# A change to a kernel

A Trainium2 kernel in raw Bass. Each change is traced through the code before it is run; then its result is given, and at the end why.

## The inputs

From the reference program:

~~~python
kernel_name = 'mk_conv_seq_d1_conv_nhwc256_a1ae2d'
~~~

The reference program's inputs, by name, type and shape:

~~~text
x: float32 [8, 80, 80, 256]
L0_conv_decay_h: float32 [8, 80, 80]
L0_conv_decay_w: float32 [8, 80, 80]
L0_conv_qkv_w: float32 [256, 768]
L0_conv_qkv_b: float32 [768]
L0_conv_proj_w: float32 [256, 256]
L0_conv_proj_b: float32 [256]
L0_conv_ln1_g: float32 [256]
L0_conv_ln1_b: float32 [256]
L0_conv_ln2_g: float32 [256]
L0_conv_ln2_b: float32 [256]
L0_conv_ffn_w1: float32 [256, 512]
L0_conv_ffn_b1: float32 [512]
L0_conv_ffn_w2: float32 [512, 256]
L0_conv_ffn_b2: float32 [256]
L0_conv_gamma: float32 [256]
~~~

## The kernel

This version passes the check below. Parts that the changes do not touch are left out, as marked.

~~~python
from contextlib import ExitStack
import concourse.bass as bass
from concourse import mybir
ALU = mybir.AluOpType
ACT = mybir.ActivationFunctionType
F32 = mybir.dt.float32
F32R = mybir.dt.float32r
I32 = mybir.dt.int32
ds = bass.ds
P = 128
HEADS = 8
EPS = 1e-5
RSQRT_SEED = float(0x5F3759DF)
NEWTON_STEPS = 3
def shifted(unit, k):
    half, par = unit
    return half + (par + k) // 2, (par + k) % 2
def index(unit):
    return 2 * unit[0] + unit[1]
def one_slot(slot, s, count):
    slot((s // 2, s % 2), lambda k: 0 <= s + k < count)
def run_slots(eng, slot, count, back, ahead, start=None, stop=None):
    start = -ahead if start is None else start
    stop = count + back if stop is None else stop
    first = max(back + back % 2, start + start % 2)
    last = (count - ahead) // 2 * 2
    for s in range(start, first):
        one_slot(slot, s, count)
    with eng.Fori(first // 2, last // 2) as half:
        for par in range(2):
            slot((half, par), lambda k: True)
    for s in range(last, stop):
        one_slot(slot, s, count)
def run_images(eng, image, images):
    with eng.Fori(0, images - 1) as b:
        image(b, True)
    image(images - 1, False)
def build(nc, x, decay_h, decay_w, qkv_w, qkv_b, proj_w, proj_b, ln1_g, ln1_b, ln2_g, ln2_b,
          ffn_w1, ffn_b1, ffn_w2, ffn_b2, gamma, v_rows, out):
    B, H, W, C = x.shape
    assert H == W and C == 2 * P and H % 8 == 0
    N = H * W
    KC = C // P
    HD = C // HEADS
    HG = HEADS // KC
    FF = ffn_w1.shape[1]
    KF = FF // P
    T = 2
    STRIP = T * P
    STRIPS = N // STRIP
    LINES = 4
    CH = LINES * W
    CHUNKS = H // LINES
    ROWS, COLS = 1, 0
    COMBOS = [(g, d) for g in range(KC) for d in (ROWS, COLS)]
    CHUNKS_IMG = len(COMBOS) * CHUNKS
    assert N % STRIP == 0 and CHUNKS % 2 == 0 and HD == 32
    with ExitStack() as ctx:
        def sb(name, shape, dt=F32):
            return ctx.enter_context(nc.sbuf_tensor(name, shape, dt))
        def sem(name):
            return ctx.enter_context(nc.semaphore(name))
        img = sb("img", [P, 3 * KC - 1, N])
        ret, q_img, k_img = img[:, 0:KC], img[:, KC - 1:2 * KC - 1], img[:, 2 * KC - 1:3 * KC - 1]
        def strip_buffers(region, n):
            w = 2 * T * C
            return [region[:, i * w:(i + 1) * w].rearrange("p (u t c) -> p u t c", u=2, t=T) for i in range(n)]
        x_first, norm_first, v_stage = strip_buffers(img[:, 0], 3)
        x_second, norm_second, x_mid, y_stage = strip_buffers(k_img[:, 0], 4)
        act_f = k_img[:, 0, 8 * T * C:8 * T * C + KF * STRIP].rearrange("p (k n) -> p k n", k=KF)
        w_qkv = sb("w_qkv", [P, 2, KC, 3 * C], F32R)
        w_proj = sb("w_proj", [P, 2, KC, C], F32R)
        w_up = sb("w_up", [P, 2, KC, FF], F32R)
        w_down = sb("w_down", [P, 2, KF, C], F32R)
        h_t = sb("h_t", [P, 2, 2, KC, STRIP], F32R)
        ret_t = sb("ret_t", [P, 2, KC, STRIP], F32R)
        act_t = sb("act_t", [P, 2, KF, STRIP], F32R)
        decay = sb("decay", [H, 2, KC, HG * H])
        ident = sb("ident", [P, P])
        v_bias = sb("v_bias", [P, C])
        proj_bias = sb("proj_bias", [P, C])
        down_bias = sb("down_bias", [P, C])
        qk_bias = sb("qk_bias", [P, 2 * KC])
        up_bias = sb("up_bias", [P, KF])
        q_blocks = sb("q_blocks", [P, 2, HG, CH])
        k_chunk = sb("k_chunk", [P, 2, CH])
        v_chunk = sb("v_chunk", [H, 2, LINES, P])
        probs = sb("probs", [H, LINES, HG * H])
        bn = sb("bn", [P, 2, T, 6])
        mean_var = sb("mean_var", [P, 2, T, 2])
        var_eps = sb("var_eps", [P, 2, T])
        neg_half = sb("neg_half", [P, 2, T])
        rstd = sb("rstd", [P, 2, T])
        newton = sb("newton", [P, 2, T])
        shift = sb("shift", [P, 2, T])
        bank = [ctx.enter_context(nc.psum_tensor(f"bank{i}", [P, 512], F32)) for i in range(8)]
        t_bank = bank[0:2]
        q_bank, k_bank, v_bank = (bank[2], bank[4]), (bank[3], bank[5]), bank[6:8]
        proj_bank, up_bank, down_bank = bank[6:8], bank[2:4], bank[4:6]
        s_bank, o_bank = bank[0:4], bank[4:6]
        w_in, dw_in = sem("w_in"), sem("dw_in")
        ident_clear, ident_done = sem("ident_clear"), sem("ident_done")
        setup_v, setup_pe, setup_ready = sem("setup_v"), sem("setup_pe"), sem("setup_ready")
        setup_link = sem("setup_link")
        xa_in = [sem(f"xa_in{u}") for u in range(2)]
        xc_in = [sem(f"xc_in{u}") for u in range(2)]
        bn_done, mv_done, ve_done = sem("bn_done"), sem("mv_done"), sem("ve_done")
        bn_seen = sem("bn_seen")
        newton_step, shift_done = sem("newton_step"), sem("shift_done")
        norm1_done, norm2_done, t_done, hi_done, lo_done = sem("norm1_done"), sem("norm2_done"), sem("t_done"), sem("hi_done"), sem("lo_done")
        q_done, k_done, v_done = sem("q_done"), sem("k_done"), sem("v_done")
        qk_stored, v_copied, v_staged = sem("qk_stored"), sem("v_copied"), sem("v_staged")
        v_out = [sem(f"v_out{u}") for u in range(2)]
        v_in = [sem(f"v_in{u}") for u in range(2)]
        chunk_ready, scores_done, probs_done = sem("chunk_ready"), sem("scores_done"), sem("probs_done")
        pv_done, o_taken = sem("pv_done"), sem("o_taken")
        xb_done, ret_hi, ret_lo, proj_done = sem("xb_done"), sem("ret_hi"), sem("ret_lo"), sem("proj_done")
        mid_done, base_done = sem("mid_done"), sem("base_done")
        up_done, gelu_done, act_hi = sem("up_done"), sem("gelu_done"), sem("act_hi")
        act_lo = [sem(f"act_lo{u}") for u in range(2)]
        down_done, final_done = sem("down_done"), sem("final_done")
        y_out = [sem(f"y_out{u}") for u in range(2)]
        def strip_no(b, s):
            return b * STRIPS + index(s)
        def ln_no(b, phase, s):
            return b * 2 * STRIPS + phase * STRIPS + index(s)
        def chunk_no(b, m, c):
            return b * CHUNKS_IMG + m * CHUNKS + index(c)
        def landed(b, s):
            return (b * ((STRIPS + 1 - s[1]) // 2) + s[0] + 1) * 16
        def all_landed(b, par):
            return (b + 1) * ((STRIPS + 1 - par) // 2) * 16
# ... lines 133 to 135 left out
        def dram_strip(view, b, s):
            return view[ds(strip_no(b, s), 1)].rearrange("s p t c -> p (s t) c")
        def tokens(img, s):
            return img[:, :, ds(index(s) * STRIP, STRIP)]
        def lines(img, g, d, c):
            if d:
                return img[:, g, ds(index(c) * CH, CH)].rearrange("p (l n) -> p l n", l=LINES)
            return img[:, g].rearrange("p (h w) -> p w h", w=W)[:, ds(index(c) * LINES, LINES)]
        raw_q = q_img.rearrange("p k n -> p (k n)")
        at = [0]
        def staging(rows, n):
            at[0] += n
            return raw_q[:rows, at[0] - n:at[0]]
# ... lines 149 to 156 left out
        g1, b1, g2, b2 = (staging(P, KC) for _ in range(4))
        raw_qk_bias, raw_up_bias = staging(P, 2 * KC), staging(P, KF)
        def low_act(eng, b, s, half):
            ks = slice(half * KF // 2, (half + 1) * KF // 2)
            eng.wait_ge(act_hi, 2 * strip_no(b, s) + half + 1)
            eng.tensor_tensor(act_t[:, 1, ks], act_f[:, ks], act_t[:, 0, ks].bitcast(F32),
                              ALU.subtract).then_inc(act_lo[half], 1)
        block = ctx.enter_context(nc.Block())
        @block.sync
        def _(sp):
            def by_chunk(v, k):
                return v.rearrange("(k p) -> p k", k=k)
            for dst, src in ((raw_qkv, qkv_w.rearrange("(k p) n -> p k n", p=P)),
                             (raw_proj, proj_w.rearrange("(k p) n -> p k n", p=P)),
# ... lines 171 to 179 left out
                             (gamma_row, gamma.partition_broadcast(P))):
                sp.dma_start(dst, src, allow_slow_non_contiguous=True).then_inc(w_in, 16)
            for d, src in enumerate((decay_h, decay_w)):
                sp.dma_start(raw_decay[:, d], src.rearrange("e q k -> q e k")).then_inc(dw_in, 16)
            def load_first(b, s, inside):
                if inside(2):
                    sp.wait_ge(norm1_done, strip_no(b, shifted(s, 2)) + 1)
                u = shifted(s, 4)
                sp.dma_start(x_first[:, u[1]], dram_strip(x_tok, b, u)).then_inc(xa_in[u[1]], 16)
            def image(b, more):
                def load_v(m, c):
                    g, d = COMBOS[m]
                    v_img = v_rows[ds(b, 1), :, :, g * P:(g + 1) * P].rearrange("b h w c -> (b h) w c")
                    span = ds(index(c) * LINES, LINES)
                    src = v_img[span].rearrange("l p c -> p l c") if d == ROWS else v_img[:, span]
                    sp.dma_start(v_chunk[:, c[1]], src).then_inc(v_in[c[1]], 16)
                def stage_v(s, inside):
                    if inside(4):
                        load_first(b, s, inside)
                    if inside(0) and not inside(1):
                        sp.wait_ge(v_out[0], landed(b, (1, 0)))
                        sp.wait_ge(v_out[1], landed(b, (0, 1)))
                        for c in range(2):
                            load_v(0, (0, c))
                    if inside(0):
                        sp.wait_ge(v_staged, strip_no(b, s) + 1)
                        sp.dma_start(dram_strip(v_tok, b, s), v_stage[:, s[1]]).then_inc(v_out[s[1]], 16)
                run_slots(sp, stage_v, STRIPS, 0, 4, start=0)
                for u in range(2):
                    sp.wait_ge(v_out[u], all_landed(b, u))
                for m in range(len(COMBOS)):
                    def slot(c, inside, m=m):
                        if inside(0) and (m or inside(-2)):
                            sp.wait_ge(pv_done, (chunk_no(b, m, c) - 1) * LINES)
                            load_v(m, c)
                    run_slots(sp, slot, CHUNKS, 4, 0)
                    if m == KC:
                        sp.wait_ge(chunk_ready, b * CHUNKS_IMG + 2 * CHUNKS)
                        for u in range(2):
                            sp.dma_start(x_second[:, u], dram_strip(x_tok, b, (0, u))).then_inc(xc_in[u], 16)
                def second_pass(s, inside):
                    if inside(2) and inside(0):
                        sp.wait_ge(mid_done, strip_no(b, s) + 1)
                        u = shifted(s, 2)
                        sp.dma_start(x_second[:, u[1]], dram_strip(x_tok, b, u)).then_inc(xc_in[u[1]], 16)
                    if inside(-2):
                        u = shifted(s, -2)
                        sp.wait_ge(final_done, strip_no(b, u) + 1)
                        sp.dma_start(dram_strip(y_tok, b, u), y_stage[:, u[1]]).then_inc(y_out[u[1]], 16)
                def next_image(slots):
                    for i in slots:
                        one_slot(lambda s, inside: load_first(b + 1, s, inside), i, STRIPS)
                run_slots(sp, second_pass, STRIPS, 2, 2, stop=STRIPS - 1)
                if more:
                    sp.wait_ge(ret_lo, (b + 1) * STRIPS)
                    next_image((-4, -3))
                one_slot(second_pass, STRIPS - 1, STRIPS)
                one_slot(second_pass, STRIPS, STRIPS)
                if more:
                    next_image((-2, -1))
                one_slot(second_pass, STRIPS + 1, STRIPS)
# ... lines 241 to 243 left out
            for u in range(2):
                sp.wait_ge(y_out[u], all_landed(B - 1, u))
        @block.gpsimd
        def _(pool):
            pool.memset(ident[:, :], 0.0).then_inc(ident_clear, 1)
            pool.wait_ge(ident_clear, 1)
            pool.affine_select(out=ident[:, :], in_=ident[:, :], compare_op=ALU.not_equal, fill=1.0,
                               base=0, pattern=[[-1, P]], channel_multiplier=1).then_inc(ident_done, 1)
            def add_row(dst, src, row):
                return pool.tensor_tensor(dst, src, row[:, :].unsqueeze(1).broadcast_to([P, T, C]), ALU.add)
            pool.wait_ge(setup_ready, 1)
            def image(b, more):
                def first_pass(s, inside):
                    pool.wait_ge(v_copied, strip_no(b, s) + 1)
                    add_row(v_stage[:, s[1]], v_stage[:, s[1]], v_bias).then_inc(v_staged, 1)
                run_slots(pool, first_pass, STRIPS, 0, 0)
                def second_pass(s, inside):
                    if inside(1):
                        u = shifted(s, 1)
                        pool.wait_ge(xc_in[u[1]], landed(b, u))
                        add_row(x_second[:, u[1]], x_second[:, u[1]], proj_bias).then_inc(xb_done, 1)
                        pool.wait_ge(ret_hi, strip_no(b, u) + 1)
                        pool.tensor_tensor(ret_t[:, 1], tokens(ret, u), ret_t[:, 0].bitcast(F32),
                                           ALU.subtract).then_inc(ret_lo, 1)
                    if inside(-1):
                        low_act(pool, b, shifted(s, -1), 0)
                    if inside(0):
                        pool.wait_ge(mid_done, strip_no(b, s) + 1)
                        if inside(-2):
                            pool.wait_ge(y_out[s[1]], landed(b, s) - 16)
                        add_row(y_stage[:, s[1]], x_mid[:, s[1]], down_bias).then_inc(base_done, 1)
                run_slots(pool, second_pass, STRIPS, 2, 1)
            run_images(pool, image, B)
        @block.tensor
        def _(pe):
# ... lines 279 to 297 left out
            def transposes(par, x_norm):
                for k in range(KC):
                    for t in range(T):
                        last = pe.transpose(t_bank[par][:, k * STRIP + t * P:k * STRIP + (t + 1) * P],
                                            x_norm[:, par, t, k * P:(k + 1) * P], ident[:, :])
                last.then_inc(t_done, 1)
            def split_product(o, left, right, chunks):
                terms = [(k, a, c) for k in range(chunks) for a, c in ((0, 0), (0, 1), (1, 0))]
                for i, (k, a, c) in enumerate(terms):
                    last = pe.matmul(o, left(a, k), right(c, k), start=(i == 0), stop=(i == len(terms) - 1))
                return last
            def first_pass(b, s, inside):
                if inside(1):
                    u = shifted(s, 1)
                    pe.wait_ge(norm1_done, strip_no(b, u) + 1)
                    transposes(u[1], norm_first)
                if inside(0):
                    pe.wait_ge(lo_done, ln_no(b, 0, s) + 1)
                    if inside(-2):
                        pe.wait_ge(qk_stored, strip_no(b, s) - 1)
                        pe.wait_ge(v_copied, strip_no(b, s) - 1)
                    h = h_t[:, s[1]]
                    for dst, col, signal in ((q_bank, 0, q_done), (k_bank, C, k_done)):
                        for g in range(KC):
                            n = col + g * P
                            last = split_product(dst[s[1]][:, g * STRIP:(g + 1) * STRIP],
                                                 lambda a, k: w_qkv[:, a, k, n:n + P],
                                                 lambda c, k: h[:, c, k, :], KC)
                        last.then_inc(signal, 1)
                    for t in range(T):
                        last = split_product(v_bank[s[1]][:, t * C:(t + 1) * C],
                                             lambda a, k: h[:, a, k, t * P:(t + 1) * P],
                                             lambda c, k: w_qkv[:, c, k, 2 * C:3 * C], KC)
                    last.then_inc(v_done, 1)
            def image(b, more):
                run_slots(pe, lambda s, inside: first_pass(b, s, inside), STRIPS, 2, 1, start=1)
                pe.wait_ge(qk_stored, (b + 1) * STRIPS)
                PAIR = 2 * LINES
                def scores(half, j):
                    c, l = (half + j // PAIR, j % PAIR // LINES), j % LINES
                    if l == 0:
                        pe.wait_ge(chunk_ready, b * CHUNKS_IMG + index(c) + 1)
                    pe.matmul(s_bank[l][:H, 0:HG * H], k_chunk[:, c[1], l * H:(l + 1) * H],
                              q_blocks[:, c[1], :, l * H:(l + 1) * H],
                              start=True, stop=True).then_inc(scores_done, 1)
                def values(half, j, first):
                    c, l = (half, j // LINES), j % LINES
                    n = b * CHUNKS_IMG + index(c)
                    if l == 0:
                        pe.wait_ge(v_in[c[1]], (b * (CHUNKS_IMG // 2) + half + 1) * 16)
                        if not first:
                            pe.wait_ge(o_taken, n - 1)
                    pe.wait_ge(probs_done, n * LINES + l + 1)
                    for e in range(HG):
                        last = pe.matmul(o_bank[c[1]][e * HD:(e + 1) * HD, l * H:(l + 1) * H],
                                         v_chunk[:, c[1], l, e * HD:(e + 1) * HD],
                                         probs[:, l, e * H:(e + 1) * H], start=True, stop=True,
                                         skip_group_check=True)
                    last.then_inc(pv_done, 1)
                LEAD = 2
                def pair(half, first=False, final=False):
                    for j in range(PAIR):
                        if not final or j + LEAD < PAIR:
                            scores(half, j + LEAD)
                        values(half, j, first)
                for j in range(LEAD):
                    scores(0, j)
                pair(0, first=True)
                with pe.Fori(1, CHUNKS_IMG // 2 - 1) as half:
                    pair(half)
                pair(CHUNKS_IMG // 2 - 1, final=True)
                def down(u, bank_used):
                    if bank_used:
                        pe.wait_ge(final_done, strip_no(b, u) - 1)
                    for half in range(2):
                        pe.wait_ge(act_lo[half], strip_no(b, u) + 1)
                        for t in range(T):
                            for k in range(half * KF // 2, (half + 1) * KF // 2):
                                for a, c in ((0, 0), (0, 1), (1, 0)):
                                    last = pe.matmul(down_bank[u[1]][:, t * C:(t + 1) * C],
                                                     act_t[:, a, k, t * P:(t + 1) * P], w_down[:, c, k, :],
                                                     start=(t == 0 and k == 0 and (a, c) == (0, 0)),
                                                     stop=(k == KF - 1 and (a, c) == (1, 0)),
                                                     skip_group_check=True)
                    last.then_inc(down_done, 1)
                def second_pass(s, inside):
                    if inside(0):
                        pe.wait_ge(ret_lo, strip_no(b, s) + 1)
                        for t in range(T):
                            last = split_product(proj_bank[s[1]][:, t * C:(t + 1) * C],
                                                 lambda a, k: ret_t[:, a, k, t * P:(t + 1) * P],
                                                 lambda c, k: w_proj[:, c, k, :], KC)
                        last.then_inc(proj_done, 1)
                    if inside(-1):
                        u = shifted(s, -1)
                        pe.wait_ge(norm2_done, strip_no(b, u) + 1)
                        transposes(u[1], norm_second)
                    if inside(-2):
                        down(shifted(s, -2), inside(-4))
                    if inside(-1):
                        u = shifted(s, -1)
                        pe.wait_ge(lo_done, ln_no(b, 1, u) + 1)
                        for n in range(KF):
                            last = split_product(up_bank[n // 2][:, n % 2 * STRIP:(n % 2 + 1) * STRIP],
                                                 lambda a, k: w_up[:, a, k, n * P:(n + 1) * P],
                                                 lambda c, k: h_t[:, u[1], c, k, :], KC)
                            if n % 2:
                                last.then_inc(up_done, 1)
# ... lines 406 to 417 left out
        def _(act):
            act.wait_ge(setup_ready, 1)
            def high_part(n, par):
                act.wait_ge(t_done, n + 1)
                act.activation(h_t[:, par, 0], t_bank[par][:, :].rearrange("p (k n) -> p k n", k=KC),
                               ACT.Copy).then_inc(hi_done, 1)
            def normalise_first(b, s):
                par = s[1]
                act.wait_ge(shift_done, strip_no(b, s) + 1)
                for t in range(T):
                    last = act.activation(norm_first[:, par, t], x_first[:, par, t], ACT.Identity,
                                          bias=shift[:, par, t:t + 1], scale=rstd[:, par, t:t + 1])
                last.then_inc(norm1_done, 1)
            def image(b, more):
                def prepare(m, c, first=False):
                    g, d = COMBOS[m]
                    if not first:
                        act.wait_ge(scores_done, (chunk_no(b, m, c) - 1) * LINES)
                    act.activation(k_chunk[:, c[1]].rearrange("p (l n) -> p l n", l=LINES),
                                   lines(k_img, g, d, c), ACT.Copy)
                    for e in range(HG):
                        rows = slice(e * HD, (e + 1) * HD)
                        last = act.activation(q_blocks[rows, c[1], e].rearrange("p (l n) -> p l n", l=LINES),
                                              lines(q_img, g, d, c)[rows], ACT.Copy)
                    last.then_inc(chunk_ready, 1)
                def first_pass(s, inside):
                    if inside(1):
                        u = shifted(s, 1)
                        high_part(ln_no(b, 0, u), u[1])
                    if inside(2):
                        normalise_first(b, shifted(s, 2))
                    if inside(0) and not inside(1):
                        act.wait_ge(qk_stored, b * STRIPS + CH // STRIP + 1)
                        prepare(0, (0, 0), first=True)
                    if inside(0):
                        for dst, src, signal, o in ((q_img, q_bank, q_done, 0), (k_img, k_bank, k_done, KC)):
                            act.wait_ge(signal, strip_no(b, s) + 1)
                            for g in range(KC):
                                last = act.activation(dst[:, g, ds(index(s) * STRIP, STRIP)],
                                                      src[s[1]][:, g * STRIP:(g + 1) * STRIP],
                                                      ACT.Identity, bias=qk_bias[:, o + g:o + g + 1])
                        last.then_inc(qk_stored, 1)
                        act.wait_ge(v_done, strip_no(b, s) + 1)
                        if inside(-2):
                            act.wait_ge(v_out[s[1]], landed(b, s) - 16)
                        act.activation(v_stage[:, s[1]], v_bank[s[1]][:, :].rearrange("p (t c) -> p t c", t=T),
                                       ACT.Copy).then_inc(v_copied, 1)
                run_slots(act, first_pass, STRIPS, 2, 2, start=0)
                act.wait_ge(qk_stored, (b + 1) * STRIPS)
                def store_rows(m, c):
                    act.wait_ge(pv_done, (chunk_no(b, m, c) + 1) * LINES)
                    act.activation(ret[:, COMBOS[m][0], ds(index(c) * CH, CH)], o_bank[c[1]][:, 0:CH],
                                   ACT.Copy).then_inc(o_taken, 1)
                for m, (g, d) in enumerate(COMBOS):
                    def slot(c, inside, m=m, d=d):
                        if inside(0) and inside(1):
                            prepare(m, shifted(c, 1), first=(m == 0 and not inside(-1)))
                        elif inside(0) and m + 1 < len(COMBOS):
                            prepare(m + 1, (0, 0))
                        if inside(-1) and d == ROWS:
                            store_rows(m, shifted(c, -1))
                    run_slots(act, slot, CHUNKS, 1, 1)
                act.wait_ge(o_taken, (b + 1) * CHUNKS_IMG)
                def second_pass(s, inside):
                    if inside(-1):
                        u = shifted(s, -1)
                        high_part(ln_no(b, 1, u), u[1])
                    if inside(1):
                        u = shifted(s, 1)
                        if inside(0):
                            act.wait_ge(proj_done, strip_no(b, u))
                        act.activation(ret_t[:, 0], tokens(ret, u), ACT.Copy).then_inc(ret_hi, 1)
                    if more and inside(-1) and not inside(0):
                        for u in range(2):
                            normalise_first(b + 1, (0, u))
                    if inside(-1):
                        n = strip_no(b, shifted(s, -1))
                        for half in range(2):
                            ks = range(half * KF // 2, (half + 1) * KF // 2)
                            act.wait_ge(up_done, 2 * n + half + 1)
                            for i, k in enumerate(ks):
                                last = act.activation(act_f[:, k], up_bank[half][:, i * STRIP:(i + 1) * STRIP],
                                                      ACT.Gelu, bias=up_bias[:, k:k + 1])
                            last.then_inc(gelu_done, 1)
                            act.wait_ge(gelu_done, 2 * n + half + 1)
                            act.activation(act_t[:, 0, ks[0]:ks[-1] + 1], act_f[:, ks[0]:ks[-1] + 1],
                                           ACT.Copy).then_inc(act_hi, 1)
                run_slots(act, second_pass, STRIPS, 1, 1)
                if more:
# ... lines 507 to 509 left out
            high_part(0, 0)
            run_images(act, image, B)
        @block.vector
        def _(dve):
            links = [0]
            def link(ins):
                links[0] += 1
                ins.then_inc(setup_link, 1)
                dve.wait_ge(setup_link, links[0])
            dve.memset(q_blocks[:, :, :, :], 0.0)
            dve.wait_ge(ident_done, 1)
            dve.wait_ge(w_in, 14 * 16)
            for k in range(KC):
                last = dve.tensor_scalar(ln1_b_cols[:, k, :], ident[:, :], 0.0, b1[:, k:k + 1], ALU.mult, ALU.add)
            last.then_inc(setup_v, 1)
            for raw, w, gain in ((raw_qkv, w_qkv, g1), (raw_up, w_up, g2)):
# ... lines 526 to 540 left out
            dve.tensor_tensor(up_bias[:, :], bank[4][:, 2 * KC:2 * KC + KF], raw_up_bias, ALU.add)
            dve.tensor_tensor(v_bias[:, :], bank[5][:, 0:C], v_bias[:, :], ALU.add).then_inc(setup_ready, 1)
            dve.wait_ge(setup_ready, 1)
            def statistics(n, par, src):
# ... lines 545 to 559 left out
                for _ in range(NEWTON_STEPS):
                    for step in (lambda: dve.tensor_tensor(t, y, y, ALU.mult),
# ... lines 562 to 564 left out
                        dve.wait_ge(newton_step, n * (3 * NEWTON_STEPS + 1) + done)
                        step().then_inc(newton_step, 1)
                        done += 1
            def statistics_first(b, s):
                n, par = ln_no(b, 0, s), s[1]
                dve.wait_ge(xa_in[par], landed(b, s))
                statistics(n, par, x_first[:, par])
                dve.wait_ge(newton_step, (n + 1) * (3 * NEWTON_STEPS + 1))
                dve.scalar_tensor_tensor(out=shift[:, par], in0=mean_var[:, par, :, 0], scalar=-1.0,
                                         in1=rstd[:, par], op0=ALU.mult, op1=ALU.mult).then_inc(shift_done, 1)
            def normalise(n, par, src, x_norm):
                dve.wait_ge(newton_step, (n + 1) * (3 * NEWTON_STEPS + 1))
                for t in range(T):
                    last = dve.tensor_scalar(x_norm[:, par, t], src[:, t], mean_var[:, par, t, 0:1],
                                             rstd[:, par, t:t + 1], ALU.subtract, ALU.mult)
                last.then_inc(norm2_done, 1)
            def low_part(n, par):
                dve.wait_ge(hi_done, n + 1)
                dve.tensor_tensor(h_t[:, par, 1], t_bank[par][:, :].rearrange("p (k n) -> p k n", k=KC),
                                  h_t[:, par, 0].bitcast(F32), ALU.subtract).then_inc(lo_done, 1)
            def first_pass(b, s, inside):
                if inside(1):
                    u = shifted(s, 1)
                    low_part(ln_no(b, 0, u), u[1])
                if inside(3):
                    statistics_first(b, shifted(s, 3))
            def image(b, more):
                run_slots(dve, lambda s, inside: first_pass(b, s, inside), STRIPS, 0, 3, start=1)
                def add_columns(m, c):
                    g = COMBOS[m][0]
                    dve.wait_ge(pv_done, (chunk_no(b, m, c) + 1) * LINES)
                    dve.tensor_tensor(lines(ret, g, COLS, c),
                                      o_bank[c[1]][:, 0:CH].rearrange("p (l n) -> p l n", l=LINES),
                                      lines(ret, g, COLS, c), ALU.add).then_inc(o_taken, 1)
                LAST = ((CHUNKS - 1) // 2, (CHUNKS - 1) % 2)
                for m, (g, d) in enumerate(COMBOS):
                    def slot(c, inside, m=m, g=g, d=d):
                        if not inside(0):
                            return
                        n = chunk_no(b, m, c)
                        for l in range(LINES):
                            if l == LINES // 2:
                                if inside(-1) and d == COLS:
                                    if not inside(-2):
                                        dve.wait_ge(o_taken, b * CHUNKS_IMG + m * CHUNKS)
                                    add_columns(m, shifted(c, -1))
                                elif not inside(-1) and m and d == ROWS:
                                    add_columns(m - 1, LAST)
                            dve.wait_ge(scores_done, n * LINES + l + 1)
                            if m or inside(-1):
                                dve.wait_ge(pv_done, n * LINES + l + 1 - LINES)
                            dve.tensor_tensor(probs[:, l], s_bank[l][:H, 0:HG * H], decay[:, d, g],
                                              ALU.mult).then_inc(probs_done, 1)
                    run_slots(dve, slot, CHUNKS, 2, 0)
                add_columns(len(COMBOS) - 1, LAST)
                def final_sum(u):
                    dve.wait_ge(down_done, strip_no(b, u) + 1)
                    dve.wait_ge(base_done, strip_no(b, u) + 1)
                    dve.tensor_tensor(y_stage[:, u[1]], down_bank[u[1]][:, :].rearrange("p (t c) -> p t c", t=T),
                                      y_stage[:, u[1]], ALU.add).then_inc(final_done, 1)
                def second_pass(s, inside):
                    if inside(-2):
                        low_act(dve, b, shifted(s, -2), 1)
                    if inside(0):
                        n = strip_no(b, s)
                        dve.wait_ge(proj_done, n + 1)
                        dve.wait_ge(xb_done, n + 1)
                        if inside(-2):
                            dve.wait_ge(base_done, n - 1)
                        dve.tensor_tensor(x_mid[:, s[1]], proj_bank[s[1]][:, :].rearrange("p (t c) -> p t c", t=T),
                                          x_second[:, s[1]], ALU.add).then_inc(mid_done, 1)
                    if inside(-1):
                        u = shifted(s, -1)
                        low_part(ln_no(b, 1, u), u[1])
                    if inside(0):
                        dve.wait_ge(mid_done, strip_no(b, s) + 1)
                        statistics(ln_no(b, 1, s), s[1], x_mid[:, s[1]])
                        normalise(ln_no(b, 1, s), s[1], x_mid[:, s[1]], norm_second)
                    if inside(-2):
                        final_sum(shifted(s, -2))
# ... lines 645 to 661 left out
NAMES = ("x", "L0_conv_decay_h", "L0_conv_decay_w", "L0_conv_qkv_w", "L0_conv_qkv_b", "L0_conv_proj_w",
         "L0_conv_proj_b", "L0_conv_ln1_g", "L0_conv_ln1_b", "L0_conv_ln2_g", "L0_conv_ln2_b",
         "L0_conv_ffn_w1", "L0_conv_ffn_b1", "L0_conv_ffn_w2", "L0_conv_ffn_b2", "L0_conv_gamma")
def kernel(**inputs):
# ... lines 666 to 670 left out
    for name in NAMES:
        a = np.ascontiguousarray(inputs[name])
        arrays[f"in_{name}"] = a
        args.append(nc.dram_tensor(f"in_{name}", a.shape, F32, kind="ExternalInput").ap())
    shape = inputs["x"].shape
    v_rows = nc.dram_tensor("v_rows", shape, F32, kind="Internal").ap()
    out = nc.dram_tensor("out", shape, F32, kind="ExternalOutput").ap()
# ... lines 678 to 681 left out
~~~

## The check

Each version is built for the chip and then run in the instruction-level simulator with its race detector on. The run must end, and the outputs must be finite and agree with the reference within bounds. A version can fail by a data race, a semaphore race, a deadlock, NaN or inf, wrong values, a read of memory that it has not written, or a refusal by the build. The simulator fills memory that was never written with NaN and refuses most reads of bytes that still belong to an earlier tile.

## Change 1, to the kernel above

~~~diff
--- before.py
+++ after.py
@@ -54,6 +54,9 @@
     ROWS, COLS = 1, 0
     COMBOS = [(g, d) for g in range(KC) for d in (ROWS, COLS)]
     CHUNKS_IMG = len(COMBOS) * CHUNKS
+    PAIR = 2
+    PAIRS = LINES // PAIR
+    POOL_HEADS = HG // 2
     assert N % STRIP == 0 and CHUNKS % 2 == 0 and HD == 32
     with ExitStack() as ctx:
         def sb(name, shape, dt=F32):
@@ -61,6 +64,7 @@
         def sem(name):
             return ctx.enter_context(nc.semaphore(name))
         img = sb("img", [P, 3 * KC - 1, N])
+        img_end = nc.sbuf_base
         ret, q_img, k_img = img[:, 0:KC], img[:, KC - 1:2 * KC - 1], img[:, 2 * KC - 1:3 * KC - 1]
         def strip_buffers(region, n):
             w = 2 * T * C
@@ -73,8 +77,10 @@
         w_up = sb("w_up", [P, 2, KC, FF], F32R)
         w_down = sb("w_down", [P, 2, KF, C], F32R)
         h_t = sb("h_t", [P, 2, 2, KC, STRIP], F32R)
-        ret_t = sb("ret_t", [P, 2, KC, STRIP], F32R)
-        act_t = sb("act_t", [P, 2, KF, STRIP], F32R)
+        q1_end = img_end - (2 * KC - 1) * N * 4
+        ret_t = nc.alloc_sbuf_tensor_at("ret_t", [P, 2, KC, STRIP], F32R, offset=q1_end - 2 * KC * STRIP * 4)
+        act_t = nc.alloc_sbuf_tensor_at("act_t", [P, 2, KF, STRIP], F32R,
+                                        offset=q1_end - 2 * (KC + KF) * STRIP * 4)
         decay = sb("decay", [H, 2, KC, HG * H])
         ident = sb("ident", [P, P])
         v_bias = sb("v_bias", [P, C])
@@ -82,8 +88,8 @@
         down_bias = sb("down_bias", [P, C])
         qk_bias = sb("qk_bias", [P, 2 * KC])
         up_bias = sb("up_bias", [P, KF])
-        q_blocks = sb("q_blocks", [P, 2, HG, CH])
-        k_chunk = sb("k_chunk", [P, 2, CH])
+        q_blocks = sb("q_blocks", [P, 2, 2, HG, CH], F32R)
+        k_chunk = sb("k_chunk", [P, 2, 2, CH], F32R)
         v_chunk = sb("v_chunk", [H, 2, LINES, P])
         probs = sb("probs", [H, LINES, HG * H])
         bn = sb("bn", [P, 2, T, 6])
@@ -93,11 +99,13 @@
         rstd = sb("rstd", [P, 2, T])
         newton = sb("newton", [P, 2, T])
         shift = sb("shift", [P, 2, T])
-        bank = [ctx.enter_context(nc.psum_tensor(f"bank{i}", [P, 512], F32)) for i in range(8)]
+        scores_all = ctx.enter_context(nc.psum_tensor("scores_all", [P, LINES, 512], F32))
+        bank = [scores_all[:, i] for i in range(LINES)]
+        bank += [ctx.enter_context(nc.psum_tensor(f"bank{i}", [P, 512], F32)) for i in range(LINES, 8)]
         t_bank = bank[0:2]
         q_bank, k_bank, v_bank = (bank[2], bank[4]), (bank[3], bank[5]), bank[6:8]
         proj_bank, up_bank, down_bank = bank[6:8], bank[2:4], bank[4:6]
-        s_bank, o_bank = bank[0:4], bank[4:6]
+        o_bank = bank[4:6]
         w_in, dw_in = sem("w_in"), sem("dw_in")
         ident_clear, ident_done = sem("ident_clear"), sem("ident_done")
         setup_v, setup_pe, setup_ready = sem("setup_v"), sem("setup_pe"), sem("setup_ready")
@@ -112,7 +120,9 @@
         qk_stored, v_copied, v_staged = sem("qk_stored"), sem("v_copied"), sem("v_staged")
         v_out = [sem(f"v_out{u}") for u in range(2)]
         v_in = [sem(f"v_in{u}") for u in range(2)]
-        chunk_ready, scores_done, probs_done = sem("chunk_ready"), sem("scores_done"), sem("probs_done")
+        part_hi = sem("part_hi")
+        low_pool, low_dve = sem("low_pool"), sem("low_dve")
+        scores_done, probs_done = sem("scores_done"), sem("probs_done")
         pv_done, o_taken = sem("pv_done"), sem("o_taken")
         xb_done, ret_hi, ret_lo, proj_done = sem("xb_done"), sem("ret_hi"), sem("ret_lo"), sem("proj_done")
         mid_done, base_done = sem("mid_done"), sem("base_done")
@@ -161,6 +171,16 @@
             eng.wait_ge(act_hi, 2 * strip_no(b, s) + half + 1)
             eng.tensor_tensor(act_t[:, 1, ks], act_f[:, ks], act_t[:, 0, ks].bitcast(F32),
                               ALU.subtract).then_inc(act_lo[half], 1)
+        def low_q(eng, b, m, c, heads, step):
+            g, d = COMBOS[m]
+            for e in heads:
+                rows = slice(e * HD, (e + 1) * HD)
+                eng.wait_ge(part_hi, chunk_no(b, m, c) * (1 + HG) + 2 + e)
+                step(eng.tensor_tensor(
+                    q_blocks[rows, c[1], 1, e].rearrange("p (l n) -> p l n", l=LINES),
+                    lines(q_img, g, d, c)[rows],
+                    q_blocks[rows, c[1], 0, e].bitcast(F32).rearrange("p (l n) -> p l n", l=LINES),
+                    ALU.subtract), e)
         block = ctx.enter_context(nc.Block())
         @block.sync
         def _(sp):
@@ -210,11 +230,11 @@
                 for m in range(len(COMBOS)):
                     def slot(c, inside, m=m):
                         if inside(0) and (m or inside(-2)):
-                            sp.wait_ge(pv_done, (chunk_no(b, m, c) - 1) * LINES)
+                            sp.wait_ge(pv_done, (chunk_no(b, m, c) - 1) * PAIRS)
                             load_v(m, c)
                     run_slots(sp, slot, CHUNKS, 4, 0)
                     if m == KC:
-                        sp.wait_ge(chunk_ready, b * CHUNKS_IMG + 2 * CHUNKS)
+                        sp.wait_ge(low_pool, (b * CHUNKS_IMG + 2 * CHUNKS) * (1 + POOL_HEADS))
                         for u in range(2):
                             sp.dma_start(x_second[:, u], dram_strip(x_tok, b, (0, u))).then_inc(xc_in[u], 16)
                 def second_pass(s, inside):
@@ -257,6 +277,22 @@
                     pool.wait_ge(v_copied, strip_no(b, s) + 1)
                     add_row(v_stage[:, s[1]], v_stage[:, s[1]], v_bias).then_inc(v_staged, 1)
                 run_slots(pool, first_pass, STRIPS, 0, 0)
+                for m, (g, d) in enumerate(COMBOS):
+                    def low_parts(c, inside, m=m, g=g, d=d):
+                        n = chunk_no(b, m, c)
+                        def step(ins, e):
+                            ins.then_inc(low_pool, 1)
+                            if e + 1 < POOL_HEADS:
+                                pool.wait_ge(low_pool, n * (1 + POOL_HEADS) + 2 + e)
+                        pool.wait_ge(part_hi, n * (1 + HG) + 1)
+                        if m or inside(-1):
+                            pool.wait_ge(low_pool, n * (1 + POOL_HEADS))
+                        step(pool.tensor_tensor(k_chunk[:, c[1], 1].rearrange("p (l n) -> p l n", l=LINES),
+                                           lines(k_img, g, d, c),
+                                           k_chunk[:, c[1], 0].bitcast(F32).rearrange("p (l n) -> p l n", l=LINES),
+                                           ALU.subtract), -1)
+                        low_q(pool, b, m, c, range(POOL_HEADS), step)
+                    run_slots(pool, low_parts, CHUNKS, 0, 0)
                 def second_pass(s, inside):
                     if inside(1):
                         u = shifted(s, 1)
@@ -332,40 +368,41 @@
             def image(b, more):
                 run_slots(pe, lambda s, inside: first_pass(b, s, inside), STRIPS, 2, 1, start=1)
                 pe.wait_ge(qk_stored, (b + 1) * STRIPS)
-                PAIR = 2 * LINES
                 def scores(half, j):
-                    c, l = (half + j // PAIR, j % PAIR // LINES), j % LINES
-                    if l == 0:
-                        pe.wait_ge(chunk_ready, b * CHUNKS_IMG + index(c) + 1)
-                    pe.matmul(s_bank[l][:H, 0:HG * H], k_chunk[:, c[1], l * H:(l + 1) * H],
-                              q_blocks[:, c[1], :, l * H:(l + 1) * H],
-                              start=True, stop=True).then_inc(scores_done, 1)
+                    c, p = (half + j // (2 * PAIRS), j % (2 * PAIRS) // PAIRS), j % PAIRS
+                    if p == 0:
+                        pe.wait_ge(low_pool, (b * CHUNKS_IMG + index(c) + 1) * (1 + POOL_HEADS))
+                        pe.wait_ge(low_dve, (b * CHUNKS_IMG + index(c) + 1) * (HG - POOL_HEADS))
+                    for l in range(p * PAIR, (p + 1) * PAIR):
+                        last = split_product(scores_all[:H, l, 0:HG * H],
+                                             lambda a, k: k_chunk[:, c[1], a, l * H:(l + 1) * H],
+                                             lambda a, k: q_blocks[:, c[1], a, :, l * H:(l + 1) * H], 1)
+                    last.then_inc(scores_done, 1)
                 def values(half, j, first):
-                    c, l = (half, j // LINES), j % LINES
+                    c, p = (half, j // PAIRS), j % PAIRS
                     n = b * CHUNKS_IMG + index(c)
-                    if l == 0:
+                    if p == 0:
                         pe.wait_ge(v_in[c[1]], (b * (CHUNKS_IMG // 2) + half + 1) * 16)
                         if not first:
                             pe.wait_ge(o_taken, n - 1)
-                    pe.wait_ge(probs_done, n * LINES + l + 1)
-                    for e in range(HG):
-                        last = pe.matmul(o_bank[c[1]][e * HD:(e + 1) * HD, l * H:(l + 1) * H],
-                                         v_chunk[:, c[1], l, e * HD:(e + 1) * HD],
-                                         probs[:, l, e * H:(e + 1) * H], start=True, stop=True,
-                                         skip_group_check=True)
+                    pe.wait_ge(probs_done, n * PAIRS + p + 1)
+                    for l in range(p * PAIR, (p + 1) * PAIR):
+                        for e in range(HG):
+                            last = pe.matmul(o_bank[c[1]][e * HD:(e + 1) * HD, l * H:(l + 1) * H],
+                                             v_chunk[:, c[1], l, e * HD:(e + 1) * HD],
+                                             probs[:, l, e * H:(e + 1) * H], start=True, stop=True,
+                                             skip_group_check=True)
                     last.then_inc(pv_done, 1)
-                LEAD = 2
-                def pair(half, first=False, final=False):
-                    for j in range(PAIR):
-                        if not final or j + LEAD < PAIR:
-                            scores(half, j + LEAD)
+                def two_chunks(half, first=False, final=False):
+                    for j in range(2 * PAIRS):
+                        if not final or j + 1 < 2 * PAIRS:
+                            scores(half, j + 1)
                         values(half, j, first)
-                for j in range(LEAD):
-                    scores(0, j)
-                pair(0, first=True)
+                scores(0, 0)
+                two_chunks(0, first=True)
                 with pe.Fori(1, CHUNKS_IMG // 2 - 1) as half:
-                    pair(half)
-                pair(CHUNKS_IMG // 2 - 1, final=True)
+                    two_chunks(half)
+                two_chunks(CHUNKS_IMG // 2 - 1, final=True)
                 def down(u, bank_used):
                     if bank_used:
                         pe.wait_ge(final_done, strip_no(b, u) - 1)
@@ -432,14 +469,13 @@
                 def prepare(m, c, first=False):
                     g, d = COMBOS[m]
                     if not first:
-                        act.wait_ge(scores_done, (chunk_no(b, m, c) - 1) * LINES)
-                    act.activation(k_chunk[:, c[1]].rearrange("p (l n) -> p l n", l=LINES),
-                                   lines(k_img, g, d, c), ACT.Copy)
+                        act.wait_ge(scores_done, (chunk_no(b, m, c) - 1) * PAIRS)
+                    act.activation(k_chunk[:, c[1], 0].rearrange("p (l n) -> p l n", l=LINES),
+                                   lines(k_img, g, d, c), ACT.Copy).then_inc(part_hi, 1)
                     for e in range(HG):
                         rows = slice(e * HD, (e + 1) * HD)
-                        last = act.activation(q_blocks[rows, c[1], e].rearrange("p (l n) -> p l n", l=LINES),
-                                              lines(q_img, g, d, c)[rows], ACT.Copy)
-                    last.then_inc(chunk_ready, 1)
+                        act.activation(q_blocks[rows, c[1], 0, e].rearrange("p (l n) -> p l n", l=LINES),
+                                       lines(q_img, g, d, c)[rows], ACT.Copy).then_inc(part_hi, 1)
                 def first_pass(s, inside):
                     if inside(1):
                         u = shifted(s, 1)
@@ -465,7 +501,7 @@
                 run_slots(act, first_pass, STRIPS, 2, 2, start=0)
                 act.wait_ge(qk_stored, (b + 1) * STRIPS)
                 def store_rows(m, c):
-                    act.wait_ge(pv_done, (chunk_no(b, m, c) + 1) * LINES)
+                    act.wait_ge(pv_done, (chunk_no(b, m, c) + 1) * PAIRS)
                     act.activation(ret[:, COMBOS[m][0], ds(index(c) * CH, CH)], o_bank[c[1]][:, 0:CH],
                                    ACT.Copy).then_inc(o_taken, 1)
                 for m, (g, d) in enumerate(COMBOS):
@@ -516,7 +552,7 @@
                 links[0] += 1
                 ins.then_inc(setup_link, 1)
                 dve.wait_ge(setup_link, links[0])
-            dve.memset(q_blocks[:, :, :, :], 0.0)
+            dve.memset(q_blocks[:, :, :, :, :].bitcast(F32), 0.0)
             dve.wait_ge(ident_done, 1)
             dve.wait_ge(w_in, 14 * 16)
             for k in range(KC):
@@ -592,30 +628,37 @@
                 run_slots(dve, lambda s, inside: first_pass(b, s, inside), STRIPS, 0, 3, start=1)
                 def add_columns(m, c):
                     g = COMBOS[m][0]
-                    dve.wait_ge(pv_done, (chunk_no(b, m, c) + 1) * LINES)
+                    dve.wait_ge(pv_done, (chunk_no(b, m, c) + 1) * PAIRS)
                     dve.tensor_tensor(lines(ret, g, COLS, c),
                                       o_bank[c[1]][:, 0:CH].rearrange("p (l n) -> p l n", l=LINES),
                                       lines(ret, g, COLS, c), ALU.add).then_inc(o_taken, 1)
+                def low_parts(m, c):
+                    low_q(dve, b, m, c, range(POOL_HEADS, HG), lambda ins, e: ins.then_inc(low_dve, 1))
                 LAST = ((CHUNKS - 1) // 2, (CHUNKS - 1) % 2)
+                low_parts(0, (0, 0))
                 for m, (g, d) in enumerate(COMBOS):
                     def slot(c, inside, m=m, g=g, d=d):
-                        if not inside(0):
-                            return
                         n = chunk_no(b, m, c)
-                        for l in range(LINES):
-                            if l == LINES // 2:
-                                if inside(-1) and d == COLS:
-                                    if not inside(-2):
-                                        dve.wait_ge(o_taken, b * CHUNKS_IMG + m * CHUNKS)
-                                    add_columns(m, shifted(c, -1))
-                                elif not inside(-1) and m and d == ROWS:
-                                    add_columns(m - 1, LAST)
-                            dve.wait_ge(scores_done, n * LINES + l + 1)
+                        for p in range(PAIRS):
+                            dve.wait_ge(scores_done, n * PAIRS + p + 1)
                             if m or inside(-1):
-                                dve.wait_ge(pv_done, n * LINES + l + 1 - LINES)
-                            dve.tensor_tensor(probs[:, l], s_bank[l][:H, 0:HG * H], decay[:, d, g],
+                                dve.wait_ge(pv_done, (n - 1) * PAIRS + p + 1)
+                            pair = slice(p * PAIR, (p + 1) * PAIR)
+                            dve.tensor_tensor(probs[:, pair], scores_all[:H, pair, 0:HG * H],
+                                              decay[:, d, g].unsqueeze(1).broadcast_to([H, PAIR, HG * H]),
                                               ALU.mult).then_inc(probs_done, 1)
-                    run_slots(dve, slot, CHUNKS, 2, 0)
+                            if p == 0:
+                                if inside(1):
+                                    low_parts(m, shifted(c, 1))
+                                elif m + 1 < len(COMBOS):
+                                    low_parts(m + 1, (0, 0))
+                        if inside(-1) and d == COLS:
+                            if not inside(-2):
+                                dve.wait_ge(o_taken, b * CHUNKS_IMG + m * CHUNKS)
+                            add_columns(m, shifted(c, -1))
+                        elif not inside(-1) and m and d == ROWS:
+                            add_columns(m - 1, LAST)
+                    run_slots(dve, slot, CHUNKS, 2, 1, start=0, stop=CHUNKS)
                 add_columns(len(COMBOS) - 1, LAST)
                 def final_sum(u):
                     dve.wait_ge(down_done, strip_no(b, u) + 1)
~~~

### Trace

**Step 1. Hunks in order.**
- Constants: PAIR=2, PAIRS=2, POOL_HEADS=2.
- `img_end = nc.sbuf_base` is taken after `img`.
- `ret_t` and `act_t` leave the allocator and are placed by address inside `img`, relative to `q1_end`.
- `q_blocks` and `k_chunk` gain a hi/lo axis and become F32R.
- Banks 0 to 3 become one tensor `scores_all`.
- `chunk_ready` is replaced by `part_hi`, `low_pool`, `low_dve`.
- New `low_q`; SP waits rescaled to PAIRS and `low_pool`.
- Pool gains `low_parts` for k and heads 0, 1.
- PE scores use `split_product`, two lines per signal, with a lead of one pair.
- ACT `prepare` signals `part_hi` five times per chunk.
- DVE: memset through a bitcast, heads 2 and 3 low parts, probs two lines at once, `add_columns` moved to the slot's end.

**Step 2. Shapes.** C=256, KC=2, HG=4. `up_bank[n // 2]` with two banks gives KF=4, FF=512. `act_f` ends at float 8·2·256+4·256=5120 of one plane, so N≥5120. N%256=0 and H%8=0 then leave H=80 or more. H=96 needs 184320 B for `img` plus 32768 B of weights, above 212992. So H=80, N=6400, STRIPS=25, CHUNKS=20, CH=320, HG·H=320.

**Step 3. Does it fit?** Bytes per partition: img 128000, weights 32768, h_t 8192, decay 5120, ident 512, three biases 3072, two small ones 32, q_blocks 20480, k_chunk 5120, v_chunk 4096, probs 5120, bn 96, mean_var 32, five of 16 = 80. The sum is 212720. The usable figure in the Trainium skill's SBUF page is about 208 KiB = 212992. Rounding the small ones to 32 B adds 112, giving 212832. It fits, narrowly.

**Step 4. Chunk semaphores.** `part_hi` counts 5 per chunk: k at 5n+1, head e at 5n+2+e, which `low_q` waits for. `low_pool` counts 3 per chunk, and PE waits 3(n+1). `low_dve` counts 2, and PE waits 2(n+1). Chunk 0: Pool waits 1, then 2 and 3 on `part_hi`; DVE waits 4 and 5. Chunk 79 of an image has the same form. Are hi buffers reused too soon? `prepare` for n waits `scores_done` ≥ 2(n-1), so chunk n-2 is scored, and its scores waited for both low parts. Closed.

**Step 5. Deadlock in the pairs?** PE order is scores(0,0); scores(0,1), values(0,0); scores(1,0), values(0,1). scores(1,0) needs DVE's low parts of chunk 1, issued after probs(0,0), which needs only scores(0,0). ACT `prepare` for 1 is first or needs chunk n-2 only. values(n,0) needs `o_taken` ≥ n-1, i.e. chunk n-2; DVE's `add_columns` of it ends slot n-1, after probs(n-1,1), whose scores precede. On ROWS, `store_rows` follows a `prepare` that needs only older scores. At the last pair `final` drops the extra scores. No cycle.

**Step 6. PSUM reuse.** scores(n,0) rewrites banks 0 and 1. PE has already passed values(n-1,0), which waited `probs_done` for the DVE read of them. probs lines are reused after `pv_done` ≥ 2(n-1)+p+1. The 2-bank DVE read takes one PSUM input and SBUF decay, which is legal. Closed.

**Step 7. k plane and x_second.** SP waits `low_pool` ≥ 3·(80b+40) before loading into plane 3. Pool's reads of k for chunks 0 to 39 are then complete, and ACT's reads preceded them through `part_hi`. Closed.

**Step 8. Where do ret_t and act_t land?** `img` has 3·KC-1=5 planes of 25600 B, numbered 0 to 4. `ret` is planes 0 and 1, `q_img` planes 1 and 2, `k_img` planes 3 and 4. The name `q1_end` suggests the end of q group 1, plane 2, which lies two planes before the end of `img`. The line is `q1_end = img_end - (2 * KC - 1) * N * 4`, three planes before it. With `img_end` the address after `img`, as named, this is the end of plane 1, which is `ret[:, 1]`.

`ret_t` takes 4096 B: floats 5376 to 6399 of plane 1. `act_t` takes 8192 B from q1_end-12288: floats 3328 to 5375. Plane 1 at float 256·u is strip u of `ret` group 1. So `act_t[:,0]` covers strips 13 to 16, `act_t[:,1]` strips 17 to 20, `ret_t[:,0]` strips 21 and 22, and `ret_t[:,1]` strips 23 and 24.

**Step 9. Is ret[:, 1] still live then?** ACT's second pass starts after `o_taken` of all chunks, so group 1 is complete. Slot -1 issues `act.activation(ret_t[:, 0], tokens(ret, u), ACT.Copy)` for u=0, overwriting strips 21 and 22 of group 1 before anything projected them. Pool's `ret_lo` for strip 0 overwrites 23 and 24, and the first `act_hi` and `act_lo` overwrite 13 to 20. The values of strips 13 to 24 are certain to be wrong.

**Step 10. Are those accesses ordered?** Middle trip, strip 13. ACT slot 12: high part of 11, `ret_hi` for 13, Gelu of 11, then `act_hi` of 11 half 0 writing `act_t[:, 0, 0:2]`, strips 13 and 14 of plane 1. Pool, after `ret_hi` ≥ 14, reads `tokens(ret, 13)` from the same bytes. What makes ACT's write follow that Pool read? ACT waits `up_done` of 11 and `gelu_done`. PE slot 12 is proj(12), transposes(11), down(10), up(11). These need `ret_lo` up to 12, `norm2_done` and `lo_done` of 11, and `act_lo` of 10. `ret_lo` of 13 is needed only by proj(13), in PE slot 13. Nothing orders Pool's read of 13 against ACT's write.

Strip 17 repeats it: Pool's `low_act` of 14 writes `act_t[:, 1, 0:2]`, strips 17 and 18, while ACT slot 16 reads `tokens(ret, 17)` having waited only `t_done` of 15 and `proj_done` of strip 16. PE issues both before down(14), the consumer of that low part. Unordered again.

**Step 11. Remaining places.** The memset on the bitcast covers both halves of `q_blocks`, so off-diagonal rows are zero in hi and lo. Setup staging lines are partly left out; no verdict rests on them.

**Step 12. Weighing.** The placement one plane too low makes `ret_t` and `act_t` alias live `ret[:, 1]`. Wrong values would follow on every schedule. The unordered Pool and ACT accesses of step 10 lie in the first image's second pass. The forecast is a data race, with wrong values as the second candidate.

Verdict before the run: it fails with a data race (chance of passing: 4 in 100).

### Result

The version failed with a semaphore race.

~~~text
SemaphoreRace: Activation (I-5016) increments semaphore 139:o_taken from 40 to 41 and is not ordered after PE (I-9846)'s wait for it >= 40, which can be met by DVE (I-7310) (incremented it to 40) and also by this update: on hardware the wait may pass after either.
~~~

## Trying a fix

The message names `o_taken`: DVE raises it to 40, Activation to 41, and PE waits for 40. With 20 chunks per combination, 40 is `add_columns` of chunk 39, 41 is `store_rows` of chunk 40, and the wait guards `values` of chunk 41, which reuses chunk 39's bank. Previously the LAST add stood before the second half of chunk 40's probs, hence before the `pv_done` that `store_rows` needs. The change moved `add_columns(m - 1, LAST)` behind both probs pairs, so ACT may count first. ACT must wait for the preceding combination's count, as DVE already does at ROWS to COLS; the slot-end placement then stays. The misplacement found in steps 8 to 10 is mended too: plane 2 ends KC planes before `img_end`.

~~~diff
--- before.py
+++ after.py
@@ -78,5 +78,5 @@
         w_down = sb("w_down", [P, 2, KF, C], F32R)
         h_t = sb("h_t", [P, 2, 2, KC, STRIP], F32R)
-        q1_end = img_end - (2 * KC - 1) * N * 4
+        q1_end = img_end - KC * N * 4
         ret_t = nc.alloc_sbuf_tensor_at("ret_t", [P, 2, KC, STRIP], F32R, offset=q1_end - 2 * KC * STRIP * 4)
         act_t = nc.alloc_sbuf_tensor_at("act_t", [P, 2, KF, STRIP], F32R,
@@ -512,4 +512,6 @@
                             prepare(m + 1, (0, 0))
                         if inside(-1) and d == ROWS:
+                            if m and not inside(-2):
+                                act.wait_ge(o_taken, b * CHUNKS_IMG + m * CHUNKS)
                             store_rows(m, shifted(c, -1))
                     run_slots(act, slot, CHUNKS, 1, 1)
~~~

ACT's increment to 41 now follows its own wait for 40, so it is ordered after every increment that PE's wait counts. DVE's add of chunk 39 needs only earlier products and chunk 41's high parts, already issued, so no cycle arises. The moved buffers lie in q group 1, dead in the second pass and rewritten only after `q_done`. The remaining risk is the meaning of `nc.sbuf_base` and faults hidden in the unreached second pass. Chance of passing: 77 in 100.

The patched version failed with a data race.

~~~text
RaceCondition: Serialization hazard (Pool instruction with Q7 core 0 reading SBUF partitions 32-47 then Pool instruction with Q7 core 2 reading SBUF partitions 32-47): the earlier instruction is Pool instruction #284 and engine Pool is only synchronized with Pool instructions through #283 when the current instruction issues; two Q7 cores both reading, or both writing, the same 16 SBUF partitions at the same time can corrupt data and hang the Pool engine (seen on trn2 hardware). Make the Pool engine wait for the earlier instruction's completion before it issues the current one.
Earlier instruction:
I-1467 :  PL TensorTensor out=[dt.float32r@q_blocks_set+168000:[[5120, 32], [1, 320]]] in=[dt.float32@img_set:R[Pool_tmp_1472][[32000, 32], [1, 4], [80, 80]], dt.float32@q_blocks_set+166720:[[5120, 32], [1, 320]]] op=AluOpType.subtract  update:S[low_pool]++1
Current instruction:
[cut]
~~~

### A second try, on top of the first

The `o_taken` race is gone from the report; a fault that it may have hidden now shows. The offset 166720 is 32 rows of 5120 elements, plus 2560 for the second buffer, plus 320: head 1 of an odd chunk, read column-wise. `step` waits after k and head 0, but `e + 1 < POOL_HEADS` skips head 1. A following chunk waits `low_pool` for it; after chunk 79 none follows. The current instruction is cut; by elimination it is likely `add_row` on `x_second`. That reads all 128 partitions, so core 2 has partitions 32-47, which core 0 reads for head 1. Its `xc_in` wait does not cover the count of 240. The change's new loop lacks a closing wait, which one line supplies for every image.

~~~diff
--- before.py
+++ after.py
@@ -294,4 +294,5 @@
                         low_q(pool, b, m, c, range(POOL_HEADS), step)
                     run_slots(pool, low_parts, CHUNKS, 0, 0)
+                pool.wait_ge(low_pool, (b + 1) * CHUNKS_IMG * (1 + POOL_HEADS))
                 def second_pass(s, inside):
                     if inside(1):
~~~

Each image adds 80 times 3 to `low_pool`, so the wait at 240 per image means that Pool's last head has completed before `add_row` issues. Pool waits only for its own earlier instructions, so no new cycle arises. Within chunks every change of start partition already has a wait. What remains is the second pass with the buffers in q group 1, whose accesses trace as ordered, and an unforeseen fault hidden there. Chance of passing: 80 in 100.

The patched version passed the check.

The pass confirms that the added waits closed both reported faults; the simulator ran it, no chip did. The `q1_end` correction ran only together with the `o_taken` wait, so no run tested it alone. The patch cures without taking back the change. ACT and Pool each wait once more at a handover. "ACT must wait" is too strong: the LAST add ahead of the second probs pair would also order the counts.

## Why change 1 failed

For a wait for at least a count, an increment that the wait did not count is safe when it is ordered after that wait or after the increments that the wait counted. With the LAST add behind both probs pairs, ACT's increment to 41 had neither order.

For this pair the checker objects to the count rather than to the bytes: chunk 41's matmuls also wait for `probs_done`, whose DVE instruction is queued behind `add_columns`, and the Trainium skill's PSUM page calls VectorE's queue strict FIFO.

The second run's rule: Pool counts its Q7 cores from the operand's start partition, so instructions with different starts can put two cores on the same 16 partitions. That hazard is real on trn2, and needs a wait for completion between them. Before the change the printed Pool instructions of an image all started at partition 0.

The trace in hindsight. Step 5's "No cycle" holds, but its reading of `o_taken` ≥ n-1 as "i.e. chunk n-2" is false at n=41, where DVE hands over to ACT without a wait; at the ROWS to COLS handover DVE's own wait keeps it true. It noted that "`add_columns` of it ends slot n-1, after probs(n-1,1)" and used this only to exclude a cycle. It did not ask which engine's increment could supply the value, although step 1 had listed `add_columns` as moved. Taking n=41 would have shown it. Step 4 recounted the new semaphores and left out the retained `o_taken`.

Step 4 also counted `low_pool` only for PE's waits, passed over Pool's own waits on it, and did not ask why `step` waits after k and after head 0. That question leads to the head without a wait and to the end of the loop.

Step 12 ranked the second pass first, though attention runs before it.

The aliasing of steps 8 to 10 is a separate fault that no run reported. It rests on `nc.sbuf_base` being the address after `img`, which no printed line defines. Its addresses and the unordered Pool and ACT accesses recount correctly. The patched version lacks it: `q1_end = img_end - KC * N * 4` is the end of plane 2, q group 1, which leaves `ret[:, 1]` alone.

To carry over. When a change moves an increment of a semaphore that two engines raise in turn, take each handover and check that the second engine's first increment is ordered after the first engine's last, or else after every wait that must not count it. A later data wait that protects the bytes does not by itself satisfy the checker. When a loop gives Pool operands a new start partition, check the wait after its last trip as well.
